# A change to a kernel

A Trainium2 kernel in raw Bass. Each change is traced through the code before it is run; then its result is given, and at the end why.

## The inputs

From the reference program:

~~~python
kernel_name = 'mk_dlrm_tower_d1_rec_r8_109c0c'
~~~

The reference program's inputs, by name, type and shape:

~~~text
dense_ctx: float32 [512, 16]
ids: int32 [512, 32]
tbl_0: float32 [125000, 64]
tbl_1: float32 [1250, 64]
tbl_2: float32 [1250, 64]
tbl_3: float32 [1000, 64]
tbl_4: float32 [1250, 64]
tbl_5: float32 [1000, 64]
tbl_6: float32 [125000, 64]
tbl_7: float32 [1000, 64]
tbl_8: float32 [125000, 64]
tbl_9: float32 [1000, 64]
tbl_10: float32 [1000, 64]
tbl_11: float32 [1000, 64]
tbl_12: float32 [1250, 64]
tbl_13: float32 [1250, 64]
tbl_14: float32 [1250, 64]
tbl_15: float32 [1250, 64]
tbl_16: float32 [12500, 64]
tbl_17: float32 [12500, 64]
tbl_18: float32 [1000, 64]
tbl_19: float32 [1000, 64]
tbl_20: float32 [1250, 64]
tbl_21: float32 [1250, 64]
tbl_22: float32 [12500, 64]
tbl_23: float32 [12500, 64]
tbl_24: float32 [1250, 64]
tbl_25: float32 [12500, 64]
tbl_26: float32 [1250, 64]
tbl_27: float32 [1000, 64]
tbl_28: float32 [1250, 64]
tbl_29: float32 [1000, 64]
tbl_30: float32 [1000, 64]
tbl_31: float32 [1000, 64]
W_top1: float32 [208, 512]
b_top1: float32 [512]
W_top2: float32 [512, 256]
b_top2: float32 [256]
W_top3: float32 [256, 1]
L0_rec_W1: float32 [128, 1024]
L0_rec_b1: float32 [128]
L0_rec_W2: float32 [128, 2048]
L0_rec_b2: float32 [128]
~~~

## The kernel

This version passes the check below.

~~~python
from collections import namedtuple
from contextlib import ExitStack
import concourse.bass as bass
from concourse import mybir
ALU = mybir.AluOpType
ACT = mybir.ActivationFunctionType
F32 = mybir.dt.float32
F32R = mybir.dt.float32r
I32 = mybir.dt.int32
P = 128
BANK = 512
B, F, D = 512, 32, 64
NC = 2
N = NC * BANK
UB = N // D
U = B // UB
Q = P // F
NG = UB // Q
T1 = 4
A_ARR, B_ARR = 4, 4
HG, MG = 64 // A_ARR, F // B_ARR
T2 = A_ARR * B_ARR
L1T = 1 + T1
PER = L1T + T2
FAR = "far"
FORM1 = ((0, 1), (FAR,), (2, 3))
MULT1 = (0, 1, 2, FAR, 3)
STEPS = len(FORM1) + T2 // 2
RING = 8
SPLIT = ((4, 5), (7,), (10, 11), (12, 13))
RESTS = (4, 5, 6, 7)
GRING = 2
HI = 1 + len(SPLIT)
CTX = 16
N1, N2 = 512, 256
HEAD_PARTS = (slice(0, B - 2 * UB), slice(B - 2 * UB, B))
HEAD_LOADS = 6
def build(nc, ids, offs, table, w1a, w1b, w1x, b1, w2, b2, wt1z1, wt1z2, bt1, wt2, bt2, wt3, ctxT, out):
    rows = nc.dram_tensor("rows", (U, 2 * F, N), F32, kind="Internal").ap()
    def fields(offset, dims):
        return bass.AP(rows.tensor, offset * N, [[2 * F * N, U]] + [[s * N, n] for s, n in dims] + [[1, N]])
    rep_src = fields(0, [(0, Q), (1, F)])
    roll_src = [fields(4 * t, [(1, Q), (1, F)]) for t in range(T1)]
    far_src = fields(F // 2, [(0, 3), (1, F)])
    b_src = [fields(MG * j, [(0, HG), (1, MG)]) for j in range(B_ARR)]
    store_dst = [bass.AP(rows.tensor, copy * F * N, [[2 * F * N, U], [NG * D, Q], [N, F], [1, NG * D]]) for copy in range(2)]
    ctx = ExitStack()
    with ctx:
        def sb(name, shape, dt=F32):
            return ctx.enter_context(nc.sbuf_tensor(name, shape, dt))
        def pb(name, shape):
            return ctx.enter_context(nc.psum_tensor(name, shape, F32))
        def sem(name):
            return ctx.enter_context(nc.semaphore(name))
        ids_sb = sb("ids_sb", [P, U * NG], I32)
        offs_sb = sb("offs_sb", [P, 1], I32)
        idx = sb("idx", [P, U * NG], I32)
        idx_now = sb("idx_now", [P, 2, NG], I32)
        gathered = [sb(f"gathered{g}", [P, NG * D]) for g in range(2)]
        rep = sb("rep", [P, N])
        roll = sb("roll", [P, T1, N])
        far = sb("far", [3 * F, N])
        hb = sb("hb", [P, B_ARR, N])
        xa = [sb(f"xa{i}", [P, N]) for i in range(A_ARR)]
        x1 = sb("x1", [P, N])
        feat1 = sb("feat1", [P, T1, N])
        feat2 = sb("feat2", [P, RING, N])
        feat_x = sb("feat_x", [3 * F, N])
        part_x = sb("part_x", [3 * F, N], F32R)
        part = sb("part", [P, GRING, 2, N], F32R)
        rest = sb("rest", [P, GRING, 2, N], F32R)
        w1_sb = sb("w1_sb", [P, T1, P])
        w1b_sb = sb("w1b_sb", [P, T1, P])
        w1x_sb = sb("w1x_sb", [3 * F, P])
        w1x_r = sb("w1x_r", [3 * F, P], F32R)
        w2_sb = sb("w2_sb", [P, T2, P])
        w2_part = sb("w2_part", [P, T2, P], F32R)
        w2_rest = sb("w2_rest", [P, T2, P], F32R)
        b1_sb, b2_sb = sb("b1_sb", [P, 1]), sb("b2_sb", [P, 1])
        wt1z1_sb, wt1z2_sb = sb("wt1z1_sb", [P, N1]), sb("wt1z2_sb", [P, N1])
        bt1_sb = sb("bt1_sb", [P, N1 // P])
        wt2_sb = sb("wt2_sb", [P, N1 // P, N2])
        bt2_sb = sb("bt2_sb", [P, N2 // P])
        wt3_sb = sb("wt3_sb", [P, N2 // P])
        z1_now, z2_now = sb("z1_now", [P, UB]), sb("z2_now", [P, UB])
        z1, z2 = sb("z1", [P, B]), sb("z2", [P, B])
        t1 = sb("t1", [P, N1 // P, B])
        t2 = sb("t2", [P, N2 // P, B])
        y_sb = sb("y_sb", [1, B])
        x1_ps = pb("x1_ps", [P, N])
        top2_ps = x1_ps[:, 0:N2 // P * B].rearrange("p (n b) -> p n b", b=B)
        x2_ps = pb("x2_ps", [P, N])
        head_ps = pb("head_ps", [P, N1 // P, B])
        y_ps = x2_ps[0:1, 0:B]
        s_ids, s_idx, s_idx_now = sem("s_ids"), sem("s_idx"), sem("s_idx_now")
        s_gather, s_store = [[sem(f"{n}{g}") for g in range(2)] for n in ("s_gather", "s_store")]
        s_store_first = sem("s_store_first")
        s_w1, s_w2, s_bias, s_head = sem("s_w1"), sem("s_w2"), sem("s_bias"), sem("s_head")
        s_ctx = sem("s_ctx")
        s_rep, s_far = sem("s_rep"), sem("s_far")
        s_roll = [sem(f"s_roll{t}") for t in range(T1)]
        s_hb = [sem(f"s_hb{j}") for j in range(B_ARR)]
        s_xa = [sem(f"s_xa{i}") for i in range(A_ARR)]
        s_w1_ready, s_w2_part, s_w2_rest = sem("s_w1_ready"), sem("s_w2_part"), sem("s_w2_rest")
        s_feat = sem("s_feat")
        s_part = sem("s_part")
        s_rest = sem("s_rest")
        s_tile = sem("s_tile")
        s_x1, s_x2 = sem("s_x1"), sem("s_x2")
        s_z1, s_z2 = sem("s_z1"), sem("s_z2")
        s_top1, s_t1, s_top2, s_t2 = sem("s_top1"), sem("s_t1"), sem("s_top2"), sem("s_t2")
        s_y_ps, s_y, s_out = sem("s_y_ps"), sem("s_y"), sem("s_out")
        def stored(pair, g):
            return (pair + g) * 32
        At = namedtuple("At", "tile step split")
        start = At(0, 0, 0)
        def at1(turn):
            return At(turn * PER + L1T, turn * STEPS + len(FORM1), turn * HI + 1)
        def at2(turn):
            return At(turn * PER + 2 * L1T, turn * STEPS + 2 * len(FORM1), turn * HI + 2)
        end = at1(U - 1)
        block = ctx.enter_context(nc.Block())
        @block.gpsimd
        def _(pool):
            def gather(u, g):
                nc.gpsimd.tensor_copy(idx_now[:, g], idx[:, bass.ds(u * NG, NG)]).then_inc(s_idx_now, 1)
                pool.wait_ge(s_idx_now, u + 1)
                pool.nop(nofuse=True)
                for n in range(NG):
                    pool.indirect_dma_start(
                        gathered[g][:, n * D:(n + 1) * D], None, table,
                        bass.IndirectOffsetOnAxis(ap=idx_now[:, g, n:n + 1], axis=0)).then_inc(s_gather[g], 16)
            def store(pair, g):
                pool.wait_ge(s_gather[g], (pair + 1) * (16 * NG))
                pool.nop(nofuse=True)
                for dst in store_dst:
                    pool.dma_start(dst[pair * 2 + g], gathered[g][:]).then_inc(s_store[g], 16)
            pool.wait_ge(s_ids, 32)
            nc.gpsimd.tensor_tensor(idx[:], ids_sb[:], offs_sb[:].to_broadcast([P, U * NG]), ALU.add).then_inc(s_idx, 1)
            pool.wait_ge(s_idx, 1)
            gather(0, 0)
            gather(1, 1)
            store(0, 1)
            pool.wait_ge(s_store_first, 32)
            gather(2, 0)
            pool.wait_ge(s_store[1], 32)
            gather(3, 1)
            for g in range(2):
                store(1, g)
            with pool.Fori(2, U // 2) as pair:
                for g in range(2):
                    pool.wait_ge(s_store[g], stored(pair - 1, g))
                    gather(pair * 2 + g, g)
                for g in range(2):
                    store(pair, g)
        @block.sync
        def _(sp):
            def load_layer1(unit, pair, g, first=False):
                if first:
                    sp.wait_ge(s_store_first, 32)
                else:
                    sp.wait_ge(s_store[g], stored(pair, g))
                    sp.nop(nofuse=True)
                sp.dma_start(rep[:], rep_src[unit]).then_inc(s_rep, 16)
                for t in range(T1):
                    sp.dma_start(roll[:, t, :], roll_src[t][unit]).then_inc(s_roll[t], 16)
                    if t == 1:
                        sp.dma_start(far[:], far_src[unit]).then_inc(s_far, 16)
            def load_b(unit, j):
                sp.dma_start(hb[:, j, :], b_src[j][unit]).then_inc(s_hb[j], 16)
            def load_a(i):
                src = x1[i:i + (HG - 1) * MG + 1:MG]
                sp.dma_start(xa[i][:], src.unsqueeze(1).to_broadcast([HG, MG, N])).then_inc(s_xa[i], 16)
            def turn(t, pair=None, g=0):
                if pair is not None:
                    sp.wait_ge(s_feat, at1(t).step + len(FORM1))
                    load_layer1(t + 2, pair, g)
                step = at2(t).step
                sp.wait_ge(s_x1, t + 2)
                sp.nop(nofuse=True)
                for i in range(A_ARR - 1):
                    sp.wait_ge(s_feat, step + B_ARR // 2 * (i + 1))
                    load_a(i)
                for j in range(B_ARR):
                    if j % 2 == 0:
                        sp.wait_ge(s_feat, step + (T2 - B_ARR + j) // 2 + 1)
                        sp.nop(nofuse=True)
                    load_b(t + 1, j)
                load_a(A_ARR - 1)
            sp.dma_start(ids_sb[:], ids).then_inc(s_ids, 16)
            sp.dma_start(offs_sb[:], offs).then_inc(s_ids, 16)
            sp.dma_start(w1_sb[:], w1a).then_inc(s_w1, 16)
            sp.dma_start(w1b_sb[:], w1b).then_inc(s_w1, 16)
            sp.dma_start(w1x_sb[:], w1x).then_inc(s_w1, 16)
            sp.dma_start(b1_sb[:], b1).then_inc(s_bias, 16)
            sp.dma_start(b2_sb[:], b2).then_inc(s_bias, 16)
            sp.dma_start(w2_sb[:], w2).then_inc(s_w2, 16)
            sp.wait_ge(s_gather[0], 16 * NG)
            for dst in store_dst:
                sp.dma_start(dst[0], gathered[0][:]).then_inc(s_store_first, 16)
            load_layer1(0, 0, 0, first=True)
            load_b(0, 0)
            load_b(0, 1)
            sp.wait_ge(s_feat, len(FORM1))
            load_layer1(1, 0, 1)
            sp.wait_ge(s_x1, 1)
            load_a(0)
            load_b(0, 2)
            load_b(0, 3)
            for i in range(1, A_ARR):
                load_a(i)
            for dst, src in ((wt1z1_sb, wt1z1), (wt1z2_sb, wt1z2), (bt1_sb, bt1),
                             (wt2_sb, wt2), (bt2_sb, bt2), (wt3_sb, wt3)):
                sp.dma_start(dst[:], src).then_inc(s_head, 16)
            with sp.Fori(0, U // 2 - 1) as pair:
                for g in range(2):
                    turn(pair * 2 + g, pair + 1, g)
            turn(U - 2)
            sp.wait_ge(s_y, 1)
            sp.dma_start(out.rearrange("b o -> o b"), y_sb[:]).then_inc(s_out, 16)
            sp.wait_ge(s_out, 16)
        @block.vector
        def _(dve):
            def form_rest(dst, value, rounded, group):
                dve.wait_ge(s_part, group + 1)
                nc.vector.tensor_tensor(dst, value, rounded.bitcast(F32), ALU.subtract).then_inc(s_rest, 1)
            def layer1(unit, at, before=None):
                dve.wait_ge(s_rep, (unit + 1) * 16)
                for n, tiles in enumerate(FORM1):
                    if tiles == (FAR,):
                        dve.wait_ge(s_far, (unit + 1) * 16)
                        out, a, b = feat_x[:], rep[0:3 * F], far[:]
                    else:
                        for t in tiles:
                            dve.wait_ge(s_roll[t], (unit + 1) * 16)
                        pair = slice(tiles[0], tiles[0] + 2)
                        out, a, b = feat1[:, pair, :], rep[:].unsqueeze(1).to_broadcast([P, 2, N]), roll[:, pair, :]
                    if before is not None:
                        dve.wait_ge(s_tile, before.tile + MULT1.index(tiles[-1]) + 1)
                    nc.vector.tensor_tensor(out, a, b, ALU.mult).then_inc(s_feat, 1)
                dve.wait_ge(s_feat, at.step + FORM1.index((FAR,)) + 1)
                form_rest(part_x[F:2 * F], feat_x[F:2 * F], part_x[F:2 * F], at.split)
            def layer2(unit, at, before=None):
                def rest_of(k):
                    q, n = SPLIT[k][0], len(SPLIT[k])
                    form_rest(rest[:, k % GRING, 0:n, :], feat2[:, q % RING:q % RING + n, :],
                              part[:, k % GRING, 0:n, :], at.split + k)
                for q in range(0, T2, 2):
                    i, j = divmod(q, B_ARR)
                    if j == 0:
                        dve.wait_ge(s_xa[i], (unit + 1) * 16)
                    if i == 0:
                        dve.wait_ge(s_hb[j], (unit + 1) * 16)
                        dve.wait_ge(s_hb[j + 1], (unit + 1) * 16)
                    if q >= RING:
                        dve.wait_ge(s_tile, at.tile + q + 1 - RING + 1)
                    elif before is not None:
                        dve.wait_ge(s_tile, before.tile + T2 + q + 1 - RING + 1)
                    slot = q % RING
                    nc.vector.tensor_tensor(feat2[:, slot:slot + 2, :], xa[i][:].unsqueeze(1).to_broadcast([P, 2, N]),
                                            hb[:, j:j + 2, :], ALU.mult).then_inc(s_feat, 1)
                    for k, after in enumerate(RESTS):
                        if after == q // 2:
                            rest_of(k)
            dve.wait_ge(s_w1, 48)
            nc.vector.tensor_tensor(w1_sb[:], w1_sb[:], w1b_sb[:], ALU.add).then_inc(s_w1_ready, 1)
            nc.vector.tensor_copy(w1x_r[:], w1x_sb[:]).then_inc(s_w1_ready, 1)
            dve.wait_ge(s_w1_ready, 2)
            nc.vector.tensor_tensor(w1x_r[2 * F:3 * F], w1x_sb[2 * F:3 * F], w1x_r[2 * F:3 * F].bitcast(F32),
                                    ALU.subtract).then_inc(s_w1_ready, 1)
            dve.wait_ge(s_w2, 16)
            nc.vector.tensor_copy(w2_part[:], w2_sb[:]).then_inc(s_w2_part, 1)
            dve.wait_ge(s_w2_part, 1)
            nc.vector.tensor_tensor(w2_rest[:], w2_sb[:], w2_part[:].bitcast(F32), ALU.subtract).then_inc(s_w2_rest, 1)
            layer1(0, start)
            layer1(1, at1(0), start)
            layer2(0, at2(0))
            with dve.Fori(1, U - 1) as t:
                layer1(t + 1, at1(t), at1(t - 1))
                layer2(t, at2(t), at2(t - 1))
            layer2(U - 1, end, at2(U - 2))
            dve.wait_ge(s_y_ps, len(HEAD_PARTS))
            nc.vector.tensor_copy(y_sb[:], y_ps).then_inc(s_y, 1)
        @block.scalar
        def _(act):
            def round_x(at, before=None):
                act.wait_ge(s_feat, at.step + FORM1.index((FAR,)) + 1)
                if before is not None:
                    act.wait_ge(s_tile, before.tile + MULT1.index(FAR) + 1)
                nc.scalar.activation(part_x[:], feat_x[:], ACT.Copy).then_inc(s_part, 1)
            def round_part(k, at, before=None):
                q, n = SPLIT[k][0], len(SPLIT[k])
                act.wait_ge(s_feat, at.step + q // 2 + 1)
                if k >= GRING:
                    act.wait_ge(s_tile, at.tile + SPLIT[k - GRING][-1] + 1)
                elif before is not None:
                    act.wait_ge(s_tile, before.tile + SPLIT[k - GRING][-1] + 1)
                nc.scalar.activation(part[:, k % GRING, 0:n, :], feat2[:, q % RING:q % RING + n, :],
                                     ACT.Copy).then_inc(s_part, 1)
            def relu_sums(samples, src, bias, dst, sums, done):
                for b in samples:
                    last = nc.scalar.activation(dst[:, b * D:(b + 1) * D], src[:, b * D:(b + 1) * D], ACT.Relu,
                                                bias=bias[:], accum_out=sums[:, b:b + 1])
                if UB - 1 in samples:
                    last.then_inc(done, 1)
            def keep(sums, kept, unit, read, done):
                act.wait_ge(read, unit + 1)
                nc.scalar.activation(kept[:, bass.ds(unit * UB, UB)], sums[:], ACT.Copy).then_inc(done, 1)
            def drain1(samples, unit, at, first=False):
                if 0 in samples:
                    act.wait_ge(s_tile, at.tile + L1T)
                    if not first:
                        act.wait_ge(s_z1, unit)
                        for i in range(A_ARR):
                            act.wait_ge(s_xa[i], unit * 16)
                relu_sums(samples, x1_ps, b1_sb, x1, z1_now, s_x1)
            def drain2(unit, at, first=False):
                act.wait_ge(s_tile, at.tile + T2)
                if not first:
                    act.wait_ge(s_z2, unit)
                relu_sums(range(UB), x2_ps, b2_sb, x2_ps, z2_now, s_x2)
                keep(z2_now, z2, unit, s_x2, s_z2)
            def turn(t, before1, before2=None):
                round_x(at1(t), before1)
                if before2 is not None:
                    drain2(t - 1, before2)
                drain1(range(8), t + 1, at1(t))
                round_part(0, at2(t), before2)
                drain1(range(8, UB), t + 1, at1(t))
                for k in range(1, len(SPLIT)):
                    round_part(k, at2(t), before2)
                keep(z1_now, z1, t + 1, s_x1, s_z1)
            def relu_top1(h):
                cols = HEAD_PARTS[h]
                for n in range(N1 // P):
                    act.wait_ge(s_top1, h * (N1 // P) + n + 1)
                    nc.scalar.activation(t1[:, n, cols], head_ps[:, n, cols], ACT.Relu,
                                         bias=bt1_sb[:, n:n + 1]).then_inc(s_t1, 1)
            def relu_top2(h):
                cols = HEAD_PARTS[h]
                for n in range(N2 // P):
                    act.wait_ge(s_top2, h * (N2 // P) + n + 1)
                    nc.scalar.activation(t2[:, n, cols], top2_ps[:, n, cols], ACT.Relu,
                                         bias=bt2_sb[:, n:n + 1]).then_inc(s_t2, 1)
            act.wait_ge(s_bias, 32)
            round_x(start)
            drain1(range(UB), 0, start, first=True)
            keep(z1_now, z1, 0, s_x1, s_z1)
            turn(0, start)
            with act.Fori(1, U - 1) as t:
                turn(t, at1(t - 1), at2(t - 1))
            act.wait_ge(s_z1, U)
            act.dma_start(z1[0:(CTX - 1) * MG + 1:MG], ctxT).then_inc(s_ctx, 16)
            drain2(U - 2, at2(U - 2))
            for k in range(len(SPLIT)):
                round_part(k, end, at2(U - 2))
            relu_top1(0)
            drain2(U - 1, end)
            relu_top2(0)
            relu_top1(1)
            relu_top2(1)
        @block.tensor
        def _(pe):
            def chunks(ps, w, x, start, stop):
                for c in range(NC):
                    last = nc.tensor.matmul(ps[:, c * BANK:(c + 1) * BANK], w, x[:, c * BANK:(c + 1) * BANK],
                                            start=start, stop=stop)
                return last
            def layer1(unit, at, first=False):
                if not first:
                    pe.wait_ge(s_x1, unit)
                for n, t in enumerate(MULT1):
                    if t == FAR:
                        pe.wait_ge(s_part, at.split + 1)
                        pe.wait_ge(s_rest, at.split + 1)
                        w, x = w1x_r[:], part_x
                    else:
                        step, = [k for k, tiles in enumerate(FORM1) if t in tiles]
                        pe.wait_ge(s_feat, at.step + step + 1)
                        w, x = w1_sb[:, t, :], feat1[:, t, :]
                    chunks(x1_ps, w, x, n == 0, n == L1T - 1).then_inc(s_tile, 1)
            def layer2(unit, at, first=False):
                if not first:
                    pe.wait_ge(s_x2, unit)
                whole = [q for q in range(T2) if not any(q in group for group in SPLIT)]
                for q in range(T2):
                    for k, group in enumerate(SPLIT):
                        if q != group[0]:
                            continue
                        pe.wait_ge(s_part, at.split + k + 1)
                        for n, g in enumerate(group):
                            chunks(x2_ps, w2_part[:, g, :], part[:, k % GRING, n, :], g == 0, False)
                            chunks(x2_ps, w2_rest[:, g, :], part[:, k % GRING, n, :], False, False)
                        pe.wait_ge(s_rest, at.split + k + 1)
                        for n, g in enumerate(group):
                            chunks(x2_ps, w2_part[:, g, :], rest[:, k % GRING, n, :],
                                   False, g == T2 - 1).then_inc(s_tile, 1)
                    if q in whole:
                        pe.wait_ge(s_feat, at.step + q // 2 + 1)
                        chunks(x2_ps, w2_sb[:, q, :], feat2[:, q % RING, :], q == 0, q == T2 - 1).then_inc(s_tile, 1)
            pe.wait_ge(s_w1_ready, 3)
            layer1(0, start, first=True)
            layer1(1, at1(0))
            pe.wait_ge(s_w2_rest, 1)
            layer2(0, at2(0), first=True)
            with pe.Fori(1, U - 1) as t:
                layer1(t + 1, at1(t))
                layer2(t, at2(t))
            def top1(h, units):
                cols = HEAD_PARTS[h]
                pe.wait_ge(s_z2, units)
                for n in range(N1 // P):
                    w = slice(n * P, (n + 1) * P)
                    nc.tensor.matmul(head_ps[:, n, cols], wt1z1_sb[:, w], z1[:, cols], start=True, stop=False)
                    nc.tensor.matmul(head_ps[:, n, cols], wt1z2_sb[:, w], z2[:, cols],
                                     start=False, stop=True).then_inc(s_top1, 1)
            def top2(h):
                cols = HEAD_PARTS[h]
                for n in range(N2 // P):
                    for k in range(N1 // P):
                        if n == 0:
                            pe.wait_ge(s_t1, h * (N1 // P) + k + 1)
                        last = nc.tensor.matmul(top2_ps[:, n, cols], wt2_sb[:, k, n * P:(n + 1) * P],
                                                t1[:, k, cols], start=k == 0, stop=k == N1 // P - 1)
                    last.then_inc(s_top2, 1)
            def top3(h):
                cols = HEAD_PARTS[h]
                for k in range(N2 // P):
                    pe.wait_ge(s_t2, h * (N2 // P) + k + 1)
                    last = nc.tensor.matmul(y_ps[:, cols], wt3_sb[:, k:k + 1], t2[:, k, cols],
                                            start=k == 0, stop=k == N2 // P - 1)
                last.then_inc(s_y_ps, 1)
            pe.wait_ge(s_head, 16 * HEAD_LOADS)
            pe.wait_ge(s_ctx, 16)
            top1(0, U - 2)
            layer2(U - 1, end)
            top2(0)
            top1(1, U)
            top3(0)
            top2(1)
            top3(1)
def kernel(**inputs):
    import numpy as np
    import concourse.bacc as bacc
    from concourse.bass_utils import run_bass_kernel_spmd
    x = {k: np.ascontiguousarray(v) for k, v in inputs.items()}
    tables = [x[f"tbl_{f}"] for f in range(F)]
    starts = np.cumsum([0] + [t.shape[0] for t in tables[:-1]]).astype(np.int32)
    f = np.arange(F)
    far = (f + F // 2) % F
    order = np.array([(r % MG % 4) * HG + r // MG + (64 if r % MG >= 4 else 0) for r in range(P)])
    w1 = x["L0_rec_W1"].reshape(P, F, F)[order]
    shift = np.arange(Q * T1).reshape(T1, Q)
    to = (f[None, None, :] + shift[:, :, None]) % F
    frm = np.broadcast_to(f, to.shape)
    w1a = w1[:, frm, to].transpose(2, 3, 1, 0).reshape(P, T1, P)
    w1b = w1[:, to, frm].transpose(2, 3, 1, 0).reshape(P, T1, P).copy()
    w1b[:F, 0] = 0.0
    w1x = np.tile(w1[:, f, far].T, (3, 1))
    w2 = x["L0_rec_W2"].reshape(P, A_ARR, HG, B_ARR, MG).transpose(2, 4, 1, 3, 0).reshape(P, T2, P)
    top1 = x["W_top1"]
    direct = order >= 64
    wt1z1 = np.zeros((P, N1), top1.dtype)
    wt1z1[direct] = top1[order[direct] - 64]
    wt1z1[0:(CTX - 1) * MG + 1:MG] = top1[64 + P:]
    arrays = {
        "ids": x["ids"].reshape(U, Q, NG, F).transpose(1, 3, 0, 2).reshape(P, U * NG),
        "offs": np.tile(starts, Q).reshape(P, 1),
        "table": np.concatenate(tables, axis=0),
        "w1a": w1a, "w1b": w1b, "w1x": w1x, "b1": x["L0_rec_b1"][order].reshape(P, 1),
        "w2": w2, "b2": x["L0_rec_b2"].reshape(P, 1),
        "wt1z1": wt1z1, "wt1z2": top1[64:64 + P],
        "bt1": x["b_top1"].reshape(N1 // P, P).T,
        "wt2": x["W_top2"].reshape(N1 // P, P, N2).transpose(1, 0, 2),
        "bt2": x["b_top2"].reshape(N2 // P, P).T,
        "wt3": x["W_top3"].reshape(N2 // P, P).T,
        "ctxT": x["dense_ctx"].T,
    }
    nc = bacc.Bacc("TRN2", target_bir_lowering=False, num_devices=1)
    feed, aps = {}, []
    for name, a in arrays.items():
        a = np.ascontiguousarray(a)
        feed["in_" + name] = a
        aps.append(nc.dram_tensor("in_" + name, a.shape, mybir.dt.from_np(a.dtype), kind="ExternalInput").ap())
    aps.append(nc.dram_tensor("out_y", (B, 1), F32, kind="ExternalOutput").ap())
    build(nc, *aps)
    return run_bass_kernel_spmd(nc, [feed], core_ids=[0]).results[0]["out_y"]
~~~

## The check

Each version is built for the chip and then run in the instruction-level simulator with its race detector on. The run must end, and the outputs must be finite and agree with the reference within bounds. A version can fail by a data race, a semaphore race, a deadlock, NaN or inf, wrong values, a read of memory that it has not written, or a refusal by the build. The simulator fills memory that was never written with NaN and refuses most reads of bytes that still belong to an earlier tile.

## Change 1, to the kernel above

~~~diff
--- before.py
+++ after.py
@@ -29,19 +29,23 @@
 RING = 8
 SPLIT = ((4, 5), (7,), (10, 11), (12, 13))
 RESTS = (4, 5, 6, 7)
+XF = F // 2
+XC = P // (NC * XF)
+XK = 3 * XF
 GRING = 2
 HI = 1 + len(SPLIT)
 CTX = 16
 N1, N2 = 512, 256
 HEAD_PARTS = (slice(0, B - 2 * UB), slice(B - 2 * UB, B))
 HEAD_LOADS = 6
-def build(nc, ids, offs, table, w1a, w1b, w1x, b1, w2, b2, wt1z1, wt1z2, bt1, wt2, bt2, wt3, ctxT, out):
+def build(nc, ids, offs, table, w1a, w1b, w1x, minus, b1, w2, b2, wt1z1, wt1z2, bt1, wt2, bt2, wt3, ctxT, out):
     rows = nc.dram_tensor("rows", (U, 2 * F, N), F32, kind="Internal").ap()
     def fields(offset, dims):
         return bass.AP(rows.tensor, offset * N, [[2 * F * N, U]] + [[s * N, n] for s, n in dims] + [[1, N]])
     rep_src = fields(0, [(0, Q), (1, F)])
     roll_src = [fields(4 * t, [(1, Q), (1, F)]) for t in range(T1)]
-    far_src = fields(F // 2, [(0, 3), (1, F)])
+    x_src = [[bass.AP(rows.tensor, side * XF * N + c * BANK, [[2 * F * N, U], [0, XC], [N, XF], [1, BANK]])
+              for c in range(NC)] for side in range(2)]
     b_src = [fields(MG * j, [(0, HG), (1, MG)]) for j in range(B_ARR)]
     store_dst = [bass.AP(rows.tensor, copy * F * N, [[2 * F * N, U], [NG * D, Q], [N, F], [1, NG * D]]) for copy in range(2)]
     ctx = ExitStack()
@@ -59,20 +63,24 @@
         gathered = [sb(f"gathered{g}", [P, NG * D]) for g in range(2)]
         rep = sb("rep", [P, N])
         roll = sb("roll", [P, T1, N])
-        far = sb("far", [3 * F, N])
+        x_sides = sb("x_sides", [P, 2, BANK])
         hb = sb("hb", [P, B_ARR, N])
         xa = [sb(f"xa{i}", [P, N]) for i in range(A_ARR)]
         x1 = sb("x1", [P, N])
         feat1 = sb("feat1", [P, T1, N])
         feat2 = sb("feat2", [P, RING, N])
-        feat_x = sb("feat_x", [3 * F, N])
-        part_x = sb("part_x", [3 * F, N], F32R)
+        feat_x = sb("feat_x", [P, BANK])
+        part_x = sb("part_x", [P, BANK], F32R)
+        split_x = sb("split_x", [P, BANK], F32R)
         part = sb("part", [P, GRING, 2, N], F32R)
         rest = sb("rest", [P, GRING, 2, N], F32R)
         w1_sb = sb("w1_sb", [P, T1, P])
         w1b_sb = sb("w1b_sb", [P, T1, P])
-        w1x_sb = sb("w1x_sb", [3 * F, P])
-        w1x_r = sb("w1x_r", [3 * F, P], F32R)
+        w1x_sb = sb("w1x_sb", [P, 2, P])
+        w1x_sum = sb("w1x_sum", [P, P])
+        w1x_part = sb("w1x_part", [P, P], F32R)
+        w1x_split = sb("w1x_split", [P, P], F32R)
+        minus_sb = sb("minus_sb", [P, 2])
         w2_sb = sb("w2_sb", [P, T2, P])
         w2_part = sb("w2_part", [P, T2, P], F32R)
         w2_rest = sb("w2_rest", [P, T2, P], F32R)
@@ -97,7 +105,7 @@
         s_store_first = sem("s_store_first")
         s_w1, s_w2, s_bias, s_head = sem("s_w1"), sem("s_w2"), sem("s_bias"), sem("s_head")
         s_ctx = sem("s_ctx")
-        s_rep, s_far = sem("s_rep"), sem("s_far")
+        s_rep, s_x_sides = sem("s_rep"), sem("s_x_sides")
         s_roll = [sem(f"s_roll{t}") for t in range(T1)]
         s_hb = [sem(f"s_hb{j}") for j in range(B_ARR)]
         s_xa = [sem(f"s_xa{i}") for i in range(A_ARR)]
@@ -165,7 +173,10 @@
                 for t in range(T1):
                     sp.dma_start(roll[:, t, :], roll_src[t][unit]).then_inc(s_roll[t], 16)
                     if t == 1:
-                        sp.dma_start(far[:], far_src[unit]).then_inc(s_far, 16)
+                        for side in range(2):
+                            for c in range(NC):
+                                half = slice(c * XC * XF, (c + 1) * XC * XF)
+                                sp.dma_start(x_sides[half, side], x_src[side][c][unit]).then_inc(s_x_sides, 16)
             def load_b(unit, j):
                 sp.dma_start(hb[:, j, :], b_src[j][unit]).then_inc(s_hb[j], 16)
             def load_a(i):
@@ -192,6 +203,7 @@
             sp.dma_start(w1_sb[:], w1a).then_inc(s_w1, 16)
             sp.dma_start(w1b_sb[:], w1b).then_inc(s_w1, 16)
             sp.dma_start(w1x_sb[:], w1x).then_inc(s_w1, 16)
+            sp.dma_start(minus_sb[:], minus).then_inc(s_w1, 16)
             sp.dma_start(b1_sb[:], b1).then_inc(s_bias, 16)
             sp.dma_start(b2_sb[:], b2).then_inc(s_bias, 16)
             sp.dma_start(w2_sb[:], w2).then_inc(s_w2, 16)
@@ -224,22 +236,30 @@
             def form_rest(dst, value, rounded, group):
                 dve.wait_ge(s_part, group + 1)
                 nc.vector.tensor_tensor(dst, value, rounded.bitcast(F32), ALU.subtract).then_inc(s_rest, 1)
+            def split_rows(dst, value, rounded, column):
+                return nc.vector.scalar_tensor_tensor(dst, rounded.bitcast(F32), minus_sb[:, column:column + 1],
+                                                      value, ALU.mult, ALU.add)
             def layer1(unit, at, before=None):
                 dve.wait_ge(s_rep, (unit + 1) * 16)
                 for n, tiles in enumerate(FORM1):
                     if tiles == (FAR,):
-                        dve.wait_ge(s_far, (unit + 1) * 16)
-                        out, a, b = feat_x[:], rep[0:3 * F], far[:]
+                        dve.wait_ge(s_x_sides, (unit + 1) * (16 * 2 * NC))
+                        out, a, b = feat_x[:], x_sides[:, 0], x_sides[:, 1]
                     else:
                         for t in tiles:
                             dve.wait_ge(s_roll[t], (unit + 1) * 16)
                         pair = slice(tiles[0], tiles[0] + 2)
                         out, a, b = feat1[:, pair, :], rep[:].unsqueeze(1).to_broadcast([P, 2, N]), roll[:, pair, :]
-                    if before is not None:
+                    if before is not None and tiles == (FAR,):
+                        dve.wait_ge(s_rest, before.split + 1)
+                    elif before is not None:
                         dve.wait_ge(s_tile, before.tile + MULT1.index(tiles[-1]) + 1)
                     nc.vector.tensor_tensor(out, a, b, ALU.mult).then_inc(s_feat, 1)
                 dve.wait_ge(s_feat, at.step + FORM1.index((FAR,)) + 1)
-                form_rest(part_x[F:2 * F], feat_x[F:2 * F], part_x[F:2 * F], at.split)
+                dve.wait_ge(s_part, at.split + 1)
+                if before is not None:
+                    dve.wait_ge(s_tile, before.tile + MULT1.index(FAR) + 1)
+                split_rows(split_x[:], feat_x[:], part_x[:], 1).then_inc(s_rest, 1)
             def layer2(unit, at, before=None):
                 def rest_of(k):
                     q, n = SPLIT[k][0], len(SPLIT[k])
@@ -262,12 +282,13 @@
                     for k, after in enumerate(RESTS):
                         if after == q // 2:
                             rest_of(k)
-            dve.wait_ge(s_w1, 48)
+            dve.wait_ge(s_w1, 64)
             nc.vector.tensor_tensor(w1_sb[:], w1_sb[:], w1b_sb[:], ALU.add).then_inc(s_w1_ready, 1)
-            nc.vector.tensor_copy(w1x_r[:], w1x_sb[:]).then_inc(s_w1_ready, 1)
+            nc.vector.tensor_tensor(w1x_sum[:], w1x_sb[:, 0], w1x_sb[:, 1], ALU.add).then_inc(s_w1_ready, 1)
             dve.wait_ge(s_w1_ready, 2)
-            nc.vector.tensor_tensor(w1x_r[2 * F:3 * F], w1x_sb[2 * F:3 * F], w1x_r[2 * F:3 * F].bitcast(F32),
-                                    ALU.subtract).then_inc(s_w1_ready, 1)
+            nc.vector.tensor_copy(w1x_part[:], w1x_sum[:]).then_inc(s_w1_ready, 1)
+            dve.wait_ge(s_w1_ready, 3)
+            split_rows(w1x_split[:], w1x_sum[:], w1x_part[:], 0).then_inc(s_w1_ready, 1)
             dve.wait_ge(s_w2, 16)
             nc.vector.tensor_copy(w2_part[:], w2_sb[:]).then_inc(s_w2_part, 1)
             dve.wait_ge(s_w2_part, 1)
@@ -286,7 +307,7 @@
             def round_x(at, before=None):
                 act.wait_ge(s_feat, at.step + FORM1.index((FAR,)) + 1)
                 if before is not None:
-                    act.wait_ge(s_tile, before.tile + MULT1.index(FAR) + 1)
+                    act.wait_ge(s_rest, before.split + 1)
                 nc.scalar.activation(part_x[:], feat_x[:], ACT.Copy).then_inc(s_part, 1)
             def round_part(k, at, before=None):
                 q, n = SPLIT[k][0], len(SPLIT[k])
@@ -366,19 +387,24 @@
                     last = nc.tensor.matmul(ps[:, c * BANK:(c + 1) * BANK], w, x[:, c * BANK:(c + 1) * BANK],
                                             start=start, stop=stop)
                 return last
+            def chunks_x(ps, start, stop):
+                for c in range(NC):
+                    held = slice(c * XC * XF, c * XC * XF + XK)
+                    last = nc.tensor.matmul(ps[:, c * BANK:(c + 1) * BANK], w1x_split[held], split_x[held],
+                                            start=start, stop=stop)
+                return last
             def layer1(unit, at, first=False):
                 if not first:
                     pe.wait_ge(s_x1, unit)
                 for n, t in enumerate(MULT1):
+                    start, stop = n == 0, n == L1T - 1
                     if t == FAR:
-                        pe.wait_ge(s_part, at.split + 1)
                         pe.wait_ge(s_rest, at.split + 1)
-                        w, x = w1x_r[:], part_x
+                        chunks_x(x1_ps, start, stop).then_inc(s_tile, 1)
                     else:
                         step, = [k for k, tiles in enumerate(FORM1) if t in tiles]
                         pe.wait_ge(s_feat, at.step + step + 1)
-                        w, x = w1_sb[:, t, :], feat1[:, t, :]
-                    chunks(x1_ps, w, x, n == 0, n == L1T - 1).then_inc(s_tile, 1)
+                        chunks(x1_ps, w1_sb[:, t, :], feat1[:, t, :], start, stop).then_inc(s_tile, 1)
             def layer2(unit, at, first=False):
                 if not first:
                     pe.wait_ge(s_x2, unit)
@@ -398,7 +424,7 @@
                     if q in whole:
                         pe.wait_ge(s_feat, at.step + q // 2 + 1)
                         chunks(x2_ps, w2_sb[:, q, :], feat2[:, q % RING, :], q == 0, q == T2 - 1).then_inc(s_tile, 1)
-            pe.wait_ge(s_w1_ready, 3)
+            pe.wait_ge(s_w1_ready, 4)
             layer1(0, start, first=True)
             layer1(1, at1(0))
             pe.wait_ge(s_w2_rest, 1)
@@ -447,7 +473,6 @@
     tables = [x[f"tbl_{f}"] for f in range(F)]
     starts = np.cumsum([0] + [t.shape[0] for t in tables[:-1]]).astype(np.int32)
     f = np.arange(F)
-    far = (f + F // 2) % F
     order = np.array([(r % MG % 4) * HG + r // MG + (64 if r % MG >= 4 else 0) for r in range(P)])
     w1 = x["L0_rec_W1"].reshape(P, F, F)[order]
     shift = np.arange(Q * T1).reshape(T1, Q)
@@ -456,7 +481,9 @@
     w1a = w1[:, frm, to].transpose(2, 3, 1, 0).reshape(P, T1, P)
     w1b = w1[:, to, frm].transpose(2, 3, 1, 0).reshape(P, T1, P).copy()
     w1b[:F, 0] = 0.0
-    w1x = np.tile(w1[:, f, far].T, (3, 1))
+    low, high = f[:XF], f[XF:]
+    w1x = np.stack([w1[:, low, high].T, w1[:, high, low].T], axis=1)
+    copy = np.arange(P) // XF % XC
     w2 = x["L0_rec_W2"].reshape(P, A_ARR, HG, B_ARR, MG).transpose(2, 4, 1, 3, 0).reshape(P, T2, P)
     top1 = x["W_top1"]
     direct = order >= 64
@@ -467,7 +494,9 @@
         "ids": x["ids"].reshape(U, Q, NG, F).transpose(1, 3, 0, 2).reshape(P, U * NG),
         "offs": np.tile(starts, Q).reshape(P, 1),
         "table": np.concatenate(tables, axis=0),
-        "w1a": w1a, "w1b": w1b, "w1x": w1x, "b1": x["L0_rec_b1"][order].reshape(P, 1),
+        "w1a": w1a, "w1b": w1b, "w1x": np.tile(w1x, (NC * XC, 1, 1)),
+        "minus": np.where(copy[:, None] == np.array([1, 2]), -1.0, 0.0).astype(np.float32),
+        "b1": x["L0_rec_b1"][order].reshape(P, 1),
         "w2": w2, "b2": x["L0_rec_b2"].reshape(P, 1),
         "wt1z1": wt1z1, "wt1z2": top1[64:64 + P],
         "bt1": x["b_top1"].reshape(N1 // P, P).T,
~~~

### Trace

1. The diff, in order.
- Constants: XF=16, XC=128/(2·16)=4, XK=48.
- `build` gains `minus`. `far_src` becomes `x_src[side][c]`.
- Buffers: `far` becomes `x_sides` [128,2,512]. `feat_x` and `part_x` shrink to [128,512]. `split_x`, `w1x_sum`, `w1x_part`, `w1x_split` and `minus_sb` are new, and `w1x_sb` becomes [128,2,128].
- `s_far` becomes `s_x_sides`, with four DMAs per unit. One more load increments `s_w1`.
- DVE: new helper `split_rows`, and changed waits around `feat_x` and in the weight preparation.
- ACT: `round_x` waits on `s_rest` in place of `s_tile`.
- PE: `chunks_x` uses 48-row operands, the `s_part` wait in layer1 goes, and `s_w1_ready` is awaited at 4.
- Host: `w1x` is stacked and tiled, and `minus` is built.

2. Source geometry. `x_src[side][c][unit]` has dims [4 stride 0][16 stride N][512 stride 1] at offset side·16·N + c·512. The destination `x_sides[half, side]` is 64 partitions by 512, with half 0:64 or 64:128. Elements: 4·16·512 = 64·512. The largest field read is 31, inside the 64 stored per unit. Partition p holds field p%16 on side 0 and 16+p%16 on side 1, for column half p//64. Every byte of `x_sides` is written by the four DMAs.

3. Are the weights aligned with that? `w1[:, low, high].T` is [16,128]. The stack gives [16,2,128], and `np.tile(..., (8,1,1))` gives [128,2,128], matching `w1x_sb`. Row p has w[l,l+16] and w[l+16,l] with l=p%16. The old sum over 32 fields of x_f·x_(f+16) counts each pair once under each weight. The new one counts x_l·x_(l+16) once with both weights added. The two agree.

4. Split arithmetic. `copy = arange(P)//16 % 4`. `minus` column 0 is -1 for copy 1, and column 1 is -1 for copy 2. `split_rows` computes rounded·minus + value, stored as F32R.
- Weights: copy 0 is the rounded w, copy 1 is w minus its rounded part, copy 2 is rounded w.
- Features: copy 0 rounded x, copy 1 rounded x, copy 2 the remainder.
- The 48 rows give part·part + rest·part + part·rest, the three terms the old 96-row operand gave. Copy 3 (rows 48:64 and 112:128) is computed but not read. Call order fits: column 1 for x, column 0 for w.

5. Weight preparation order. `s_w1` gets four increments of 16 (w1a, w1b, w1x, minus), and DVE waits 64, so `minus_sb` has landed. `s_w1_ready` 1 is the `w1_sb` add and 2 is `w1x_sum`. A wait for 2 precedes the copy to `w1x_part` (3), and a wait for 3 precedes the split (4). The Trainium skill says a DVE read after write needs a semaphore; both have one. PE waits 4 before any layer 1 matmul.

6. Can `s_x_sides` be met by the wrong increments? Unit 0 adds 64 and DVE waits 64. Unit 1 is loaded only after `s_feat` reaches 3, which the unit 0 products give. In a middle turn t=5, load of unit 7 waits `at1(5).step + 3` = 58+3 = 61, the end of layer1(6), whose FAR product waited 448 = 7·64. So only the awaited unit is in flight. Last wait is 32·64 = 2048. This also closes overwriting `x_sides` while it is read.

7. `feat_x` reuse. Its readers are ACT `round_x` and DVE `split_rows`. The product now waits `s_rest >= before.split + 1`. layer1(0) brings `s_rest` to 1, layer1(1) to 2, layer2(0) to 6, layer1(2) to 7. layer1(1) waits 1; layer1(2) waits at1(0).split+1 = 2; the last, layer1(31), waits at1(29).split+1 = 147. Each is the previous `split_rows`, which itself followed `s_part >= at.split + 1`, hence the previous `round_x`. Both readers are ordered.

8. `part_x` reuse. PE no longer reads it; only `split_rows` does. `round_x(at1(0), start)` waits `s_rest` 1, then turn 1 waits 2. Each is the previous read completed. ACT counts `s_part` 1, 2, 3..6, 7, matching DVE's waits of 1, 2 and 7. The removed `s_tile` wait protected a PE read that no longer exists.

9. `split_x` reuse. The writer is DVE, the reader PE. Before writing, DVE waits `before.tile + 4`: 4 for layer1(1), at1(0).tile+4 = 9 for layer1(2), at1(29).tile+4 = 618 for layer1(31). FAR is the fourth chunk pair, and its increment sits on the second matmul. The skill says matmuls complete in program order, so both halves were read. PE waits `s_rest >= at.split + 1`, after the full write. Dropping PE's `s_part` wait loses nothing.

10. Does a cycle arise? ACT's `round_x` for unit 1 needs product 1 and split 0; split 1 needs that round and PE tile 4 of unit 0. Tile 4 needs split 0. All point backwards. In a middle turn, ACT does `round_x` before its drains, so DVE's wait for it depends on nothing later.

11. Matmul operands. `w1x_split[held]` is [48,128] and `split_x[held]` is [48,512]; starts are 0 and 64, and 64+48 = 112 is inside 128. Starts of 0 and 64 are legal row positions for these operands, and both operands share one. Output is one 512-column bank. Could two row tiles collide in a bank? c=0 writes the first bank and c=1 the second. The neighbouring full-height matmuls occupy the same row groups, and matmuls stay in order. `start` is False for FAR since n=3, so accumulation continues in both banks.

12. DVE operands: all SBUF, all starting at partition 0, the scalar a [P,1] fp32 column. No cross-quadrant pair exists. F32R outputs come from DVE writes of that dtype, so the rounding holds.

13. Space per partition: `x_sides` +0, `feat_x` and `part_x` -4096, `split_x` +2048, `w1x_sb` +512, the three weight tiles +1024 net, `minus_sb` +8: a decrease of 504 bytes before padding. Argument order `w1x, minus, b1` matches the dictionary.

14. Forecast: no fault was found. The riskiest new access is the rewrite of `split_x` under PE's reads, closed by `dve.wait_ge(s_tile, before.tile + MULT1.index(FAR) + 1)`. A little doubt stays with the 48-row operands at partition 64. The version should pass.

Verdict before the run: it passes the check (chance of passing: 88 in 100).

### Result

The version passed the check.

## Why change 1 passed

A near version failed with a data race:

~~~text
RaceCondition: Single-core race (core 0)
WRITE(feat_x) without proper synchronization with prior op READ(feat_x) which is DVE instruction #10, but this WRITE is only synchronized with DVE instructions through #9.
Prior Instruction I-500 : DVE TensorScalarPtr wait:S[s_part]>=1 out=[dt.float32r@split_x_set:[[512, 128], [1, 512]]] in=[dt.float32@part_x_set:[[512, 128], [1, 512]], dt.float32@minus_sb_set+1:[[2, 128], [1, 1]], dt.float32@feat_x_set:[[512, 128], [1, 512]]] op0=AluOpType.mult reverse0=False op1=AluOpType.add reverse1=False apply_transpose=False is_tensor_scalar_addr=False is_scalar_tensor_tensor=True is_tensor_tensor_scan=False negate_second_output=False  update:S[s_rest]++1
[cut]
~~~

From that version to this one:

~~~diff
--- before.py
+++ after.py
@@ -251,5 +251,7 @@
                         pair = slice(tiles[0], tiles[0] + 2)
                         out, a, b = feat1[:, pair, :], rep[:].unsqueeze(1).to_broadcast([P, 2, N]), roll[:, pair, :]
-                    if before is not None and tiles != (FAR,):
+                    if before is not None and tiles == (FAR,):
+                        dve.wait_ge(s_rest, before.split + 1)
+                    elif before is not None:
                         dve.wait_ge(s_tile, before.tile + MULT1.index(tiles[-1]) + 1)
                     nc.vector.tensor_tensor(out, a, b, ALU.mult).then_inc(s_feat, 1)
~~~

The place most easily broken is the reuse of `feat_x`. In the kernel before the change, its product waited on `s_tile` for the previous FAR matmul. PE had itself waited on `s_part` and `s_rest`, so both readers were finished.

The change replaces that wait with `dve.wait_ge(s_rest, before.split + 1)`. `split_rows` increments `s_rest` only after it has read `feat_x`, and it runs after `s_part >= at.split + 1`, so `round_x` is covered too. In layer1(1) the value is 1, in layer1(2) 2.

The near version excluded FAR from any wait there. Counting DVE instructions, six prepare weights, 7 to 9 are the products of layer1(0), and 10 is its `split_rows`. That is the READ in the message; the WRITE is likely the FAR product of layer1(1). Its `s_x_sides` wait rests on a load issued after `s_feat` reached 3, which covers exactly through #9. Nothing covered #10.

The deciding rule behind the message: a DVE write needs a wait or an explicit drain that covers an earlier DVE read of the same bytes. The Trainium skill's measurement concerns same-engine read-after-write; it does not measure this write-after-read, and no chip run is shown.

The trace in hindsight. Step 7 decided it: it named both readers of `feat_x` and followed the new `s_rest` wait through 1, 2 and 147, all of which recount correctly. Steps 8 and 9 did the same for `part_x` and `split_x`; 4, 9 and 618 hold, as do 61, 448 and 2048 in step 6 and the 504 bytes in step 13. The pass settles that the build and simulator accept the 48-row operands starting at partition 64; chip behaviour was not run.

To carry over. When a change drops a matmul wait that had indirectly covered DVE's own earlier read of a buffer, check that a wait, directly or through another engine, or an explicit drain still covers that last DVE read before the next DVE write, since this checker does not take DVE's program order as protection.
